# A change to a kernel

A Trainium2 kernel in raw Bass. Each change is traced through the code before it is run; then its result is given, and at the end why.

## The inputs

From the reference program:

~~~python
kernel_name = 'mk_cond_resid_d2_seqx_r4_969e3c'
~~~

The reference program's inputs, by name, type and shape:

~~~text
x: float32 [2, 1024, 256]
fside_Bx8_0: float32 [2, 8]
condB_sharedgateprob: float32 [2]
itok_B_0_2: int32 [2]
L0_cond_Wg: float32 [8, 256, 1024]
L0_cond_Wu: float32 [8, 256, 1024]
L0_cond_Wd: float32 [8, 1024, 256]
L0_cond_Sg: float32 [256, 1024]
L0_cond_Su: float32 [256, 1024]
L0_cond_Sd: float32 [1024, 256]
L1_cond_W1: float32 [256, 64]
L1_cond_b1: float32 [64]
L1_cond_v: float32 [64]
~~~

## The kernel

This version passes the check below. Parts that the changes do not touch are left out, as marked.

~~~python
from contextlib import ExitStack
import concourse.bass as bass
from concourse import mybir
F32 = mybir.dt.float32
F32R = mybir.dt.float32r
I32 = mybir.dt.int32
ALU = mybir.AluOpType
ACT = mybir.ActivationFunctionType
AX_X = mybir.AxisListType.X
P = 128
BANK = 512
NEG_INF = -1e30
def cond_resid_kernel(nc, x, fside, shared_gate, prompt_type, Wg, Wu, Wd, Sg, Su, Sd, W1, b1, v, out):
    B, S, D = x.shape
    E, _, F = Wg.shape
    A = W1.shape[1]
    KD = D // P
    NT = S // BANK
    NJ = S // P
    NEXP = E + 1
    TILES = 4
    STEPS = NEXP * F // (P * TILES)
    HALVES = F // (P * TILES)
    UNITS = TILES * NT
    UB = STEPS * UNITS
# ... lines 26 to 34 stand in the diff
    with ExitStack() as ctx:
        def sb(name, shape, dt=F32):
            return ctx.enter_context(nc.sbuf_tensor(name, shape, dt))
        def bank(name):
            return ctx.enter_context(nc.psum_tensor(name, [P, BANK], F32))
        def sem(name):
            return ctx.enter_context(nc.semaphore(name))
        x_nat = sb("x_nat", [P, B, NJ, D])
        xT = sb("xT", [P, B, KD, S])
        xT_hi = sb("xT_hi", [P, B, KD, S], F32R)
        xT_lo = sb("xT_lo", [P, B, KD, S], F32R)
        raw_gu = sb("raw_gu", [P, NSLOT, 2 * KD, SW])
        raw_d = sb("raw_d", [P, NSLOT, SLOT, D])
        wgu_hi = sb("wgu_hi", [P, TILES, 2 * KD, P], F32R)
        wgu_lo = sb("wgu_lo", [P, TILES, 2 * KD, P], F32R)
        wd_hi = sb("wd_hi", [P, TILES, D], F32R)
        wd_lo = sb("wd_lo", [P, TILES, D], F32R)
        gate_silu = sb("gate_silu", [P, 2, BANK])
        h = sb("h", [P, 2, BANK])
        h_hi = sb("h_hi", [P, HS, BANK], F32R)
        h_lo = sb("h_lo", [P, HS, BANK], F32R)
# ... lines 56 to 63 left out
        w_before = sb("w_before", [P, B])
        w_after = sb("w_after", [P, B])
        w_self = sb("w_self", [P, B])
        f_before = sb("f_before", [P, B])
        f_after = sb("f_after", [P, B])
        f_self = sb("f_self", [P, B])
        W1_sb = sb("W1_sb", [P, KD, A])
        b1_sb = sb("b1_sb", [A, 1])
        v_sb = sb("v_sb", [A, 1])
        v_rep = sb("v_rep", [A, P])
        ones = sb("ones", [P, P])
        zero = sb("zero", [P, 1])
        ident = sb("ident", [P, P])
        before = sb("before", [P, P])
        after = sb("after", [P, P])
# ... lines 79 to 82 left out
        blk_mask = sb("blk_mask", [NJ, B, S])
        cnt_rest = sb("cnt_rest", [P, B])
        cnt_slope = sb("cnt_slope", [P, B])
        cnt = sb("cnt", [P, B, NJ])
        attnT = sb("attnT", [A, B, S])
        score = sb("score", [P, B, S])
        score_self = sb("score_self", [P, B, S])
        max_before = sb("max_before", [P, B, S])
        qmax = sb("qmax", [P, B, S])
        score_col = sb("score_col", [P, B, NJ])
        blk_max = sb("blk_max", [P, B, NJ])
        blk_max_diag = sb("blk_max_diag", [NJ, B, NJ])
        blk_max_col = sb("blk_max_col", [NJ, B])
        e_blk = sb("e_blk", [P, B, NJ])
        e_diag = sb("e_diag", [P, B, NJ, NJ])
        carry = sb("carry", [NJ, B, S])
        blk_before, blk_after = (qmax[0:NJ, i, :].rearrange("i (j p) -> i j p", p=P) for i in range(2))
        probT = score_self[:].rearrange("p b (j q) -> p b j q", q=P)
        x1 = sb("x1", [P, B, NJ, XA])
        blk_sum = sb("blk_sum", [NJ, B, D + 1])
# ... lines 103 to 110 stand in the diff
        ones_ready = sem("ones_ready")
        ident_ready = sem("ident_ready")
        const_step = sem("const_step")
        gate_step = sem("gate_step")
        xT_done = sem("xT_done")
        xT_copied = sem("xT_copied")
        x_hi_done = sem("x_hi_done")
        x_split0 = sem("x_split0")
        x_hi1_done = sem("x_hi1_done")
        x_split1 = sem("x_split1")
        staged = [sem(f"staged{s}") for s in range(NSLOT)]
        gu_hi_done = sem("gu_hi_done")
        gu_split = sem("gu_split")
        d_hi_done = sem("d_hi_done")
        d_split = sem("d_split")
        gate_done = sem("gate_done")
        up_done = sem("up_done")
        silu_done = sem("silu_done")
        h_done = sem("h_done")
        h_hi_done = sem("h_hi_done")
        h_split = sem("h_split")
        down_done = sem("down_done")
        x1T_done = sem("x1T_done")
        attn_done = sem("attn_done")
        tanh_done = sem("tanh_done")
        x1_done = sem("x1_done")
# ... lines 137 to 143 stand in the diff
        e_done = sem("e_done")
        carry_arg = sem("carry_arg")
        carry_done = sem("carry_done")
# ... lines 147 to 171 stand in the diff
            def load_x(b, t):
                n = NJ // NT
                sp.dma_start(x_nat[:, b, t * n:(t + 1) * n, :], x_dram[b, t]).then_inc(x_loaded[b][t], 16)
            def load_slot(s, g, u, d, f0):
                for n, w in enumerate((g, u)):
                    sp.dma_start(raw_gu[:, s, n * KD:(n + 1) * KD, :],
                                 w[:, f0:f0 + SW].rearrange("(k p) f -> p k f", p=P)).then_inc(staged[s], 16)
                sp.dma_start(raw_d[:, s, :, :],
                             d[f0:f0 + SW, :].rearrange("(j p) d -> p j d", p=P)).then_inc(staged[s], 16)
            def load_expert(g, u, d, slot0, fresh=False):
# ... lines 182 to 195 left out
            with sp.Fori(1, E) as e:
                load_expert(Wg[e], Wu[e], Wd[e], e * per)
            load_expert(Sg, Su, Sd, E * per)
            with sp.Fori(0, E) as e:
                load_expert(Wg[e], Wu[e], Wd[e], e * per + NEXP * per)
            load_expert(Sg, Su, Sd, (NEXP + E) * per)
            for b in range(B):
                for t in range(NT):
                    n = NJ // NT
                    sp.wait_ge(out_done, b * NJ + (t + 1) * n)
                    sp.dma_start(out_dram[b, t], x_nat[:, b, t * n:(t + 1) * n, :]).then_inc(stored, 16)
            sp.wait_ge(stored, 16 * B * NT)
        @block.gpsimd
        def _(pool):
            steps = [0]
            def const(ins):
                steps[0] += 1
                ins.then_inc(const_step, 1)
                pool.wait_ge(const_step, steps[0])
            nc.gpsimd.memset(zero[:], 0.0).then_inc(ones_ready, 1)
            nc.gpsimd.memset(ones[:], 1.0).then_inc(ones_ready, 1)
            pool.wait_ge(ones_ready, 2)
            nc.gpsimd.affine_select(out=ident[:], in_=ones[:], compare_op=ALU.is_equal, fill=0.0, base=0,
                                    pattern=[[1, P]], channel_multiplier=-1).then_inc(ident_ready, 1)
            def split_tile(f, step, first=False):
                s, j = f // SLOT, f % SLOT
                n = step * TILES + f
                if j == 0:
                    pool.wait_ge(staged[s], (step + 1) * 3 * 16)
                gu = raw_gu[:, s, :, j * P:(j + 1) * P]
                if not first:
                    pool.wait_ge(up_done, (n - TILES + 1) * NT)
                nc.gpsimd.tensor_tensor(wgu_hi[:, f, :, :], gu,
                                        zero[:, 0:1].unsqueeze(2).broadcast_to([P, 2 * KD, P]), ALU.add).then_inc(gu_hi_done, 1)
                pool.wait_ge(gu_hi_done, n + 1)
                nc.gpsimd.tensor_tensor(wgu_lo[:, f, :, :], gu, wgu_hi[:, f, :, :].bitcast(F32),
                                        ALU.subtract).then_inc(gu_split, 1)
                if not first:
                    pool.wait_ge(down_done, (n - TILES + 1) * NT)
                nc.gpsimd.tensor_tensor(wd_hi[:, f, :], raw_d[:, s, j, :], zero[:, 0:1].broadcast_to([P, D]),
                                        ALU.add).then_inc(d_hi_done, 1)
                pool.wait_ge(d_hi_done, n + 1)
                nc.gpsimd.tensor_tensor(wd_lo[:, f, :], raw_d[:, s, j, :], wd_hi[:, f, :].bitcast(F32),
                                        ALU.subtract).then_inc(d_split, 1)
            for f in range(TILES):
                split_tile(f, 0, first=True)
            pool.wait_ge(xT_copied, 2 * KD * NT)
            for k in range(KD):
                for t in range(NT):
                    half = slice(t * BANK, (t + 1) * BANK)
                    nc.gpsimd.tensor_copy(xT_hi[:, 1, k, half], xT[:, 1, k, half]).then_inc(x_hi1_done, 1)
# ... lines 247 to 259 stand in the diff
                                              pattern=[[sign, NJ], [0, P]], channel_multiplier=-sign))
            const(nc.gpsimd.affine_select(out=eye[:], in_=ones[:, 0:NJ * NJ].rearrange("p (i j) -> p i j", j=NJ),
                                          compare_op=ALU.is_equal, fill=0.0, base=0,
                                          pattern=[[1, NJ], [-1, NJ]], channel_multiplier=0))
# ... lines 264 to 269 stand in the diff
            const(nc.gpsimd.tensor_scalar(is_pre[:], ptype[:], 0.0, None, ALU.is_equal))
            const(nc.gpsimd.tensor_scalar(is_post[:], ptype[:], 1.0, None, ALU.is_equal))
            const(nc.gpsimd.tensor_scalar(w_before[:], is_post[:], -1.0, 1.0, ALU.mult, ALU.add))
            const(nc.gpsimd.tensor_scalar(w_after[:], is_pre[:], -1.0, 1.0, ALU.mult, ALU.add))
            const(nc.gpsimd.tensor_tensor(w_self[:], is_pre[:], is_post[:], ALU.add))
            for flag, w in ((f_before, w_before), (f_after, w_after), (f_self, w_self)):
                const(nc.gpsimd.tensor_scalar(flag[:], w[:], 1.0, -NEG_INF, ALU.subtract, ALU.mult))
            const(nc.gpsimd.tensor_tensor(cnt_slope[:], w_before[:], w_after[:], ALU.subtract))
# ... lines 278 to 283 stand in the diff
                const(nc.gpsimd.tensor_scalar(mask[:, b, :], ident[:], w_self[:, one], None, ALU.mult))
# ... lines 285 to 304 stand in the diff
                                        ALU.subtract).then_inc(carry_arg, 1)
        @block.scalar
        def _(act):
            act.dma_start(probs[:], fside.unsqueeze(0).broadcast_to([P, B, E])).then_inc(gates_loaded, 16)
            act.dma_start(sg[:], shared_gate.unsqueeze(0).broadcast_to([P, B])).then_inc(gates_loaded, 16)
            act.dma_start(ptype_i[:], prompt_type.unsqueeze(0).broadcast_to([P, B])).then_inc(l1_loaded, 16)
            act.dma_start(W1_sb[:], W1.rearrange("(k p) a -> p k a", p=P)).then_inc(l1_loaded, 16)
            act.dma_start(b1_sb[:], b1.unsqueeze(1)).then_inc(l1_loaded, 16)
            act.dma_start(v_sb[:], v.unsqueeze(1)).then_inc(l1_loaded, 16)
            for b in range(B):
                for t in range(NT):
                    for k in range(KD):
# ... lines 317 to 371 stand in the diff
            nc.vector.tensor_scalar(sg_rest[:], sg[:], -1.0, 1.0, ALU.mult, ALU.add).then_inc(gate_step, 1)
            dve.wait_ge(gate_step, 1)
            for b in range(B):
                for n in range(HALVES):
                    nc.vector.tensor_scalar(gates[:, b, 0:E, n], probs[:, b, :], sg_rest[:, b:b + 1], None,
                                            ALU.mult).then_inc(gate_step, 1)
                    nc.vector.tensor_copy(gates[:, b, E:NEXP, n], sg[:, b:b + 1]).then_inc(gate_step, 1)
            gate_of = gates[:].rearrange("p b e n -> p (b e n)")
            for t in range(NT):
                for k in range(KD):
                    n = t * KD + k + 1
                    half = slice(t * BANK, (t + 1) * BANK)
                    dve.wait_ge(xT_copied, n)
                    nc.vector.tensor_copy(xT_hi[:, 0, k, half], xT[:, 0, k, half]).then_inc(x_hi_done, 1)
                    dve.wait_ge(x_hi_done, n)
# ... lines 387 to 475 stand in the diff
                n = NJ // NT
                for t in range(NT):
                    pe.wait_ge(x_loaded[b][t], 16)
                    for k in range(KD):
                        if b:
                            pe.wait_ge(xT_copied, ((b - 1) * NT + t) * KD + k + 1)
                        for j in range(n):
                            last = nc.tensor.transpose(acc[k][t][:, j * P:(j + 1) * P],
                                                       x_nat[:, b, t * n + j, k * P:(k + 1) * P], ident[:])
                        last.then_inc(xT_done, 1)
            def three_pass(ps, w_hi, w_lo, a_hi, a_lo, start, stop):
# ... lines 487 to 504 stand in the diff
                    pe.wait_ge(d_split, step * TILES + (f + 1))
# ... lines 506 to 623 stand in the diff
    import numpy as np
    import concourse.bacc as bacc
    from concourse.bass_utils import run_bass_kernel_spmd
    nc = bacc.Bacc("TRN2", target_bir_lowering=False, num_devices=1)
    arrays, args = {}, []
    for name in _INS:
        a = np.ascontiguousarray(inputs[name])
        arrays[f"in_{name}"] = a
        args.append(nc.dram_tensor(f"in_{name}", a.shape, mybir.dt.from_np(a.dtype), kind="ExternalInput").ap())
    args.append(nc.dram_tensor("out_x", inputs["x"].shape, F32, kind="ExternalOutput").ap())
    cond_resid_kernel(nc, *args)
    return run_bass_kernel_spmd(nc, [arrays], core_ids=[0]).results[0]["out_x"]
~~~

## The check

Each version is built for the chip and then run in the instruction-level simulator with its race detector on. The run must end, and the outputs must be finite and agree with the reference within bounds. A version can fail by a data race, a semaphore race, a deadlock, NaN or inf, wrong values, a read of memory that it has not written, or a refusal by the build. The simulator fills memory that was never written with NaN and refuses most reads of bytes that still belong to an earlier tile.

## Change 1, to the kernel above

~~~diff
--- before.py
+++ after.py
@@ -26,9 +26,11 @@
     SLOT = 2
     NSLOT = TILES // SLOT
     SW = SLOT * P
-    HS = 4
     LAG = 2
+    HS = LAG
+    LAST = UNITS + UNITS // 2
     JB = BANK // D
+    NB = NJ // JB
     XA = D + 4
     x_dram = x.rearrange("b (h j p) d -> b h p j d", p=P, j=NJ // NT)
     out_dram = out.rearrange("b (h j p) d -> b h p j d", p=P, j=NJ // NT)
@@ -103,8 +105,9 @@
         den = sb("den", [P, B, NJ])
         rden = sb("rden", [P, B, NJ])
         acc = [[bank(f"acc{d}{t}") for t in range(NT)] for d in range(KD)]
-        gate_ps = [bank(f"gate{i}") for i in range(2)]
-        up_ps = [bank(f"up{i}") for i in range(2)]
+        gate_ps = bank("gate_ps")
+        up_ps = bank("up_ps")
+        spare = [bank(f"spare{i}") for i in range(2)]
         x_loaded = [[sem(f"x_loaded{b}{t}") for t in range(NT)] for b in range(B)]
         gates_loaded = sem("gates_loaded")
         l1_loaded = sem("l1_loaded")
@@ -137,7 +140,7 @@
         x1_copied = sem("x1_copied")
         score_done = sem("score_done")
         score_copied = sem("score_copied")
-        self_done = sem("self_done")
+        self_copied = sem("self_copied")
         col_done = sem("col_done")
         col_copied = sem("col_copied")
         dve_l1 = sem("dve_l1")
@@ -147,25 +150,28 @@
         prob_done = sem("prob_done")
         sum_done = sem("sum_done")
         sum_copied = sem("sum_copied")
-        den_done = sem("den_done")
         pool_done = sem("pool_done")
         out_done = sem("out_done")
         stored = sem("stored")
+        MAXIMA = ("before0", "after0", "before", "after", "max1", "qmax", "parg")
+        BLOCKS = ("blkmax", "diag", "blkcol", "earg")
         DVE_L1 = {}
-        for b in range(B):
-            for s in ("before0", "before", "after0", "after", "max1", "qmax", "parg", "blkmax", "diag", "blkcol", "earg"):
-                DVE_L1[s, b] = len(DVE_L1) + 1
-        for b in range(B):
-            for s in ("ediag", "den", "rden"):
-                DVE_L1[s, b] = len(DVE_L1) + 1
+        def dve_steps(b, *names):
+            for name in names:
+                DVE_L1[name, b] = len(DVE_L1) + 1
+        HEAD = NB
+        dve_steps(0, *MAXIMA, *BLOCKS, "ediag")
+        dve_steps(0, *(f"{x}{j}" for j in range(HEAD) for x in ("den", "rden")))
+        dve_steps(1, *BLOCKS, *MAXIMA[:4], "ediag", *MAXIMA[4:])
+        dve_steps(0, *(f"{x}{j}" for j in range(HEAD, NJ) for x in ("den", "rden")))
+        dve_steps(1, *(f"{x}{j}" for j in range(NJ) for x in ("den", "rden")))
         CONST_STEPS = 2 + 4 + 1 + 2 + 1 + 1 + 6 + 3 + 3 + B * (2 + 4 + 3 + 2)
-        ATTN = [gate_ps[0], up_ps[0]]
-        X1 = [gate_ps[1], up_ps[1]]
-        SCORE = [[acc[b][t] for t in range(NT)] for b in range(B)]
-        COL = [ATTN[b][:, 0:NJ] for b in range(B)]
-        DEN = [ATTN[b][:, NJ:2 * NJ] for b in range(B)]
-        SUM = [X1[b][0:NJ, 0:D + 1] for b in range(B)]
-        POOLED = [acc[d][t] for d in range(KD) for t in range(NT)]
+        ATTN = spare
+        X1 = [spare[1], spare[0]]
+        SCORE = [spare, [gate_ps, up_ps]]
+        COL = spare[0][:, 0:NJ]
+        SUM = [ps[0:NJ, 0:D + 1] for ps in (gate_ps, up_ps)]
+        POOLED = [acc[d][t] for t in range(NT) for d in range(KD)]
         block = ctx.enter_context(nc.Block())
         @block.sync
         def _(sp):
@@ -247,13 +253,14 @@
                     pool.wait_ge(x_hi1_done, k * NT + t + 1)
                     nc.gpsimd.tensor_tensor(xT_lo[:, 1, k, half], xT[:, 1, k, half],
                                             xT_hi[:, 1, k, half].bitcast(F32), ALU.subtract).then_inc(x_split1, 1)
-            with pool.Fori(1, 2) as step:
-                for f in range(TILES):
-                    split_tile(f, step)
+            def split_steps(first, end):
+                with pool.Fori(first, end) as step:
+                    for f in range(TILES):
+                        split_tile(f, step)
+            split_steps(1, 2)
             for m, sign in ((before, 1), (after, -1)):
-                nc.gpsimd.affine_select(out=m[:], in_=ones[:], compare_op=ALU.is_gt, fill=0.0, base=0,
-                                        pattern=[[sign, P]], channel_multiplier=-sign).then_inc(const_step, 1)
-                steps[0] += 1
+                const(nc.gpsimd.affine_select(out=m[:], in_=ones[:], compare_op=ALU.is_gt, fill=0.0, base=0,
+                                              pattern=[[sign, P]], channel_multiplier=-sign))
             for m, sign in ((blk_before, 1), (blk_after, -1)):
                 const(nc.gpsimd.memset(m, 1.0))
                 const(nc.gpsimd.affine_select(out=m, in_=m, compare_op=ALU.is_gt, fill=0.0, base=0,
@@ -264,6 +271,7 @@
             const(nc.gpsimd.iota(pos_i[:], pattern=[[P, NJ]], base=0, channel_multiplier=1))
             const(nc.gpsimd.tensor_copy(pos[:], pos_i[:]))
             const(nc.gpsimd.memset(x1[:, :, :, D:XA], 1.0))
+            split_steps(2, 3)
             pool.wait_ge(l1_loaded, 4 * 16)
             const(nc.gpsimd.tensor_scalar(v_rep[:], ones[0:A, :], v_sb[:, 0:1], None, ALU.mult))
             const(nc.gpsimd.tensor_copy(ptype[:], ptype_i[:]))
@@ -278,6 +286,7 @@
             const(nc.gpsimd.tensor_scalar(cnt_rest[:], w_after[:], float(S - 1), None, ALU.mult))
             const(nc.gpsimd.tensor_tensor(cnt_rest[:], cnt_rest[:], w_self[:], ALU.add))
             for b in range(B):
+                split_steps(3 + b, 4 + b)
                 one = slice(b, b + 1)
                 const(nc.gpsimd.tensor_scalar(cnt[:, b, :], pos[:], cnt_slope[:, one], cnt_rest[:, one],
                                               ALU.mult, ALU.add))
@@ -285,20 +294,15 @@
                 for m, w in ((before, w_before), (after, w_after)):
                     const(nc.gpsimd.tensor_scalar(probT[:, b, 0, :], m[:], w[:, one], None, ALU.mult))
                     const(nc.gpsimd.tensor_tensor(mask[:, b, :], mask[:, b, :], probT[:, b, 0, :], ALU.add))
-                const(nc.gpsimd.tensor_scalar(blk_mask[:, b], blk_before.rearrange("i j p -> i (j p)"), w_before[0:NJ, one], None, ALU.mult))
+                const(nc.gpsimd.tensor_scalar(blk_mask[:, b], blk_before.rearrange("i j p -> i (j p)"),
+                                              w_before[0:NJ, one], None, ALU.mult))
                 const(nc.gpsimd.tensor_scalar(carry[:, b], blk_after.rearrange("i j p -> i (j p)"),
                                               w_after[0:NJ, one], None, ALU.mult))
                 const(nc.gpsimd.tensor_tensor(blk_mask[:, b], blk_mask[:, b], carry[:, b], ALU.add))
                 for m in (mask[:, b], blk_mask[:, b]):
                     const(nc.gpsimd.tensor_scalar(m, m, 1.0, -NEG_INF, ALU.subtract, ALU.mult))
             assert steps[0] == CONST_STEPS
-            with pool.Fori(2, B * STEPS) as step:
-                for f in range(TILES):
-                    split_tile(f, step)
-            for b in range(B):
-                pool.wait_ge(score_copied, NT * (b + 1))
-                nc.gpsimd.tensor_scalar(score_self[:, b, :], score[:, b, :], f_self[:, b:b + 1], None,
-                                        ALU.add).then_inc(self_done, 1)
+            split_steps(3 + B, B * STEPS)
             for b in range(B):
                 pool.wait_ge(dve_l1, DVE_L1["qmax", b])
                 nc.gpsimd.tensor_tensor(carry[:, b], blk_mask[:, b], qmax[0:NJ, b, :],
@@ -317,55 +321,78 @@
                         act.wait_ge(xT_done, (b * NT + t) * KD + k + 1)
                         nc.scalar.activation(xT[:, b, k, t * BANK:(t + 1) * BANK], acc[k][t][:],
                                              ACT.Copy).then_inc(xT_copied, 1)
-            with act.Fori(0, B * STEPS) as step:
-                for u in range(UNITS):
-                    act.wait_ge(gate_done, step * UNITS + (u + 1))
-                    nc.scalar.activation(gate_silu[:, u % 2, :], gate_ps[u % 2][:], ACT.Silu).then_inc(silu_done, 1)
+            def silu(u, step):
+                act.wait_ge(gate_done, step * UNITS + (u + 1))
+                nc.scalar.activation(gate_silu[:, u % 2, :], gate_ps[:], ACT.Silu).then_inc(silu_done, 1)
             def tanh(b):
                 for t in range(NT):
                     act.wait_ge(attn_done, b * NT + t + 1)
                     nc.scalar.activation(attnT[:, b, t * BANK:(t + 1) * BANK], ATTN[t][0:A, :], ACT.Tanh,
                                          bias=b1_sb[:, 0:1]).then_inc(tanh_done, 1)
-            def copy_x1(b):
-                for n in range(NJ // JB):
-                    act.wait_ge(x1_done, b * (NJ // JB) + n + 1)
+            def copy_score(b):
+                for t in range(NT):
+                    half = slice(t * BANK, (t + 1) * BANK)
+                    act.wait_ge(score_done, b * NT + t + 1)
+                    nc.scalar.activation(score[:, b, half], SCORE[b][t][:], ACT.Copy).then_inc(score_copied, 1)
+                for t in range(NT):
+                    half = slice(t * BANK, (t + 1) * BANK)
+                    nc.scalar.activation(score_self[:, b, half], SCORE[b][t][:], ACT.Identity,
+                                         bias=f_self[:, b:b + 1]).then_inc(self_copied, 1)
+            def copy_col(b):
+                act.wait_ge(col_done, b + 1)
+                nc.scalar.activation(score_col[:, b, :], COL, ACT.Copy).then_inc(col_copied, 1)
+            def copy_x1(b, *banks):
+                for n in banks:
+                    act.wait_ge(x1_done, b * NB + n + 1)
                     nc.scalar.activation(x1[:, b, n * JB:(n + 1) * JB, 0:D],
                                          X1[n % 2][:].rearrange("p (j d) -> p j d", d=D),
                                          ACT.Copy).then_inc(x1_copied, 1)
-            def copy_score(b):
-                for t in range(NT):
-                    act.wait_ge(score_done, b * NT + t + 1)
-                    nc.scalar.activation(score[:, b, t * BANK:(t + 1) * BANK], SCORE[b][t][:],
-                                         ACT.Copy).then_inc(score_copied, 1)
-            def copy_col(b):
-                act.wait_ge(col_done, b + 1)
-                nc.scalar.activation(score_col[:, b, :], COL[b], ACT.Copy).then_inc(col_copied, 1)
-            def exps(b):
+            def exp_blocks(b):
                 act.wait_ge(dve_l1, DVE_L1["earg", b])
                 nc.scalar.activation(e_blk[:, b, :], e_blk[:, b, :], ACT.Exp).then_inc(e_done, 1)
+            def copy_sum(b):
+                act.wait_ge(sum_done, b + 1)
+                nc.scalar.activation(blk_sum[:, b, :], SUM[b], ACT.Copy).then_inc(sum_copied, 1)
+            def exp_carry(b):
                 act.wait_ge(carry_arg, b + 1)
+                act.wait_ge(dve_l1, DVE_L1["blkcol", b])
                 nc.scalar.activation(carry[:, b, :], carry[:, b, :], ACT.Exp,
                                      bias=blk_max_col[:, b:b + 1]).then_inc(carry_done, 1)
+            def exp_probs(b):
                 act.wait_ge(dve_l1, DVE_L1["parg", b])
                 act.wait_ge(col_copied, b + 1)
                 for j in range(NJ):
                     nc.scalar.activation(probT[:, b, j, :], probT[:, b, j, :], ACT.Exp,
                                          bias=score_col[:, b, j:j + 1]).then_inc(prob_done, 1)
-            def copy_sum(b):
-                act.wait_ge(sum_done, b + 1)
-                nc.scalar.activation(blk_sum[:, b, :], SUM[b], ACT.Copy).then_inc(sum_copied, 1)
-            tanh(0)
-            copy_x1(0)
+            with act.Fori(0, B * STEPS - 2) as step:
+                for u in range(UNITS):
+                    silu(u, step)
+            for n in range(2 * UNITS):
+                silu(n % UNITS, B * STEPS - 2 + n // UNITS)
+                k = n - (2 * UNITS - LAST)
+                if k == 0:
+                    tanh(0)
+                elif k == 1:
+                    copy_score(0)
+                elif k == 2:
+                    copy_col(0)
+                elif k == 3:
+                    copy_x1(0, 0, 1)
+                elif k == 4:
+                    copy_x1(0, 2, 3)
+            exp_blocks(0)
+            exp_carry(0)
+            exp_probs(0)
+            copy_sum(0)
             tanh(1)
-            copy_score(0)
-            copy_x1(1)
             copy_score(1)
-            copy_col(0)
+            copy_x1(1, 0)
             copy_col(1)
-            exps(0)
-            copy_sum(0)
-            exps(1)
+            copy_x1(1, 1, 2, 3)
+            exp_blocks(1)
             copy_sum(1)
+            exp_carry(1)
+            exp_probs(1)
         @block.vector
         def _(dve):
             dve.wait_ge(gates_loaded, 2 * 16)
@@ -387,89 +414,131 @@
                     nc.vector.tensor_tensor(xT_lo[:, 0, k, half], xT[:, 0, k, half],
                                             xT_hi[:, 0, k, half].bitcast(F32), ALU.subtract).then_inc(x_split0, 1)
             dve.wait_ge(gate_step, 1 + 2 * B * HALVES)
-            for b in range(B):
-                with dve.Fori(b * STEPS, (b + 1) * STEPS) as step:
-                    for u in range(UNITS):
-                        n = step * UNITS + (u + 1)
-                        i, s = u % 2, u % HS
-                        dve.wait_ge(silu_done, n)
-                        dve.wait_ge(up_done, n)
-                        nc.vector.scalar_tensor_tensor(out=h[:, i, :], in0=gate_silu[:, i, :],
-                                                       scalar=gate_of[:, bass.ds(step, 1)], in1=up_ps[i][:],
-                                                       op0=ALU.mult, op1=ALU.mult).then_inc(h_done, 1)
-                        dve.wait_ge(h_done, n)
-                        nc.vector.tensor_copy(h_hi[:, s, :], h[:, i, :]).then_inc(h_hi_done, 1)
-                        dve.wait_ge(h_hi_done, n)
-                        nc.vector.tensor_tensor(h_lo[:, s, :], h[:, i, :], h_hi[:, s, :].bitcast(F32),
-                                                ALU.subtract).then_inc(h_split, 1)
+            def hidden(u, step):
+                n = step * UNITS + (u + 1)
+                i, s = u % 2, u % HS
+                dve.wait_ge(silu_done, n)
+                dve.wait_ge(up_done, n)
+                nc.vector.scalar_tensor_tensor(out=h[:, i, :], in0=gate_silu[:, i, :],
+                                               scalar=gate_of[:, bass.ds(step, 1)], in1=up_ps[:],
+                                               op0=ALU.mult, op1=ALU.mult).then_inc(h_done, 1)
+                dve.wait_ge(h_done, n)
+                nc.vector.tensor_copy(h_hi[:, s, :], h[:, i, :]).then_inc(h_hi_done, 1)
+                dve.wait_ge(h_hi_done, n)
+                nc.vector.tensor_tensor(h_lo[:, s, :], h[:, i, :], h_hi[:, s, :].bitcast(F32),
+                                        ALU.subtract).then_inc(h_split, 1)
+            def residual(b):
                 dve.wait_ge(down_done, (b + 1) * UB)
                 for t in range(NT):
                     for k in range(KD):
                         half = slice(t * BANK, (t + 1) * BANK)
                         nc.vector.tensor_tensor(xT[:, b, k, half], acc[k][t][:], xT[:, b, k, half],
                                                 ALU.add).then_inc(x1T_done, 1)
+            counted = [0]
             def step_done(name, b, ins):
+                counted[0] += 1
+                assert DVE_L1[name, b] == counted[0]
                 ins.then_inc(dve_l1, 1)
-                return DVE_L1[name, b]
             def after_step(name, b):
                 dve.wait_ge(dve_l1, DVE_L1[name, b])
-            def maxima(b):
-                one = slice(b, b + 1)
+            def max_ends(b):
+                step_done("before0", b, nc.vector.memset(max_before[:, b, 0:1], NEG_INF))
+                step_done("after0", b, nc.vector.memset(qmax[:, b, S - 1:S], NEG_INF))
+            def max_scan_before(b):
                 sc = score[:, b, :]
-                step_done("before0", b, nc.vector.memset(max_before[:, b, 0:1], NEG_INF))
                 dve.wait_ge(score_copied, NT * (b + 1))
                 step_done("before", b, nc.vector.tensor_tensor_scan(
                     max_before[:, b, 1:S], sc[:, 0:S - 1], sc[:, 0:S - 1], NEG_INF, ALU.max, ALU.max))
-                step_done("after0", b, nc.vector.memset(qmax[:, b, S - 1:S], NEG_INF))
+            def max_scan_after(b):
+                sc = score[:, b, :]
                 step_done("after", b, nc.vector.tensor_tensor_scan(
                     qmax[:, b, S - 2::-1], sc[:, S - 1:0:-1], sc[:, S - 1:0:-1], NEG_INF, ALU.max, ALU.max))
+            def max_join_before(b):
                 after_step("before", b)
-                dve.wait_ge(self_done, b + 1)
-                dve.wait_ge(const_step, CONST_STEPS)
+                dve.wait_ge(self_copied, NT * (b + 1))
                 step_done("max1", b, nc.vector.scalar_tensor_tensor(
-                    out=score_self[:, b, :], in0=max_before[:, b, :], scalar=f_before[:, one],
+                    out=score_self[:, b, :], in0=max_before[:, b, :], scalar=f_before[:, b:b + 1],
                     in1=score_self[:, b, :], op0=ALU.add, op1=ALU.max))
+            def max_join_after(b):
                 after_step("max1", b)
                 step_done("qmax", b, nc.vector.scalar_tensor_tensor(
-                    out=qmax[:, b, :], in0=qmax[:, b, :], scalar=f_after[:, one],
+                    out=qmax[:, b, :], in0=qmax[:, b, :], scalar=f_after[:, b:b + 1],
                     in1=score_self[:, b, :], op0=ALU.add, op1=ALU.max))
+            def prob_args(b):
                 after_step("qmax", b)
                 step_done("parg", b, nc.vector.tensor_tensor(
                     probT[:, b], mask[:, b, :].unsqueeze(1).broadcast_to([P, NJ, P]),
                     qmax[:, b, :].rearrange("p (j q) -> p j q", q=P), ALU.subtract))
+            def block_maxima(b):
+                dve.wait_ge(score_copied, NT * (b + 1))
                 step_done("blkmax", b, nc.vector.tensor_reduce(
-                    blk_max[:, b, :], sc.rearrange("p (j l) -> p j l", l=P), AX_X, ALU.max))
+                    blk_max[:, b, :], score[:, b, :].rearrange("p (j l) -> p j l", l=P), AX_X, ALU.max))
                 after_step("blkmax", b)
                 step_done("diag", b, nc.vector.tensor_tensor(
                     blk_max_diag[:, b, :], blk_max[0:NJ, b, :], ident[0:NJ, 0:NJ], ALU.mult))
                 after_step("diag", b)
                 step_done("blkcol", b, nc.vector.tensor_reduce(
-                    blk_max_col[:, one], blk_max_diag[:, b, :], AX_X, ALU.add))
+                    blk_max_col[:, b:b + 1], blk_max_diag[:, b, :], AX_X, ALU.add))
                 dve.wait_ge(col_copied, b + 1)
                 step_done("earg", b, nc.vector.tensor_tensor(
                     e_blk[:, b, :], score_col[:, b, :], blk_max[:, b, :], ALU.subtract))
-            def weights(b):
+            def block_weights(b):
                 dve.wait_ge(e_done, b + 1)
                 step_done("ediag", b, nc.vector.tensor_tensor(
                     e_diag[:, b], e_blk[:, b, :].unsqueeze(2).broadcast_to([P, NJ, NJ]), eye[:], ALU.mult))
-            def finish(b):
-                dve.wait_ge(den_done, b + 1)
-                step_done("den", b, nc.vector.tensor_tensor(den[:, b, :], DEN[b], cnt[:, b, :], ALU.mult))
-                after_step("den", b)
-                step_done("rden", b, nc.vector.reciprocal(rden[:, b, :], den[:, b, :]))
-                after_step("rden", b)
-                for j in range(NJ):
-                    dve.wait_ge(pool_done, b * NJ // JB + j // JB + 1)
-                    nc.vector.scalar_tensor_tensor(
-                        out=x_nat[:, b, j, :], in0=POOLED[j // JB][:, j % JB * D:(j % JB + 1) * D],
-                        scalar=rden[:, b, j:j + 1], in1=x1[:, b, j, 0:D], op0=ALU.mult,
-                        op1=ALU.add).then_inc(out_done, 1)
-            maxima(0)
-            maxima(1)
-            weights(0)
-            finish(0)
-            weights(1)
-            finish(1)
+            def finish(b, blocks):
+                for j in blocks:
+                    ps = POOLED[j % len(POOLED)]
+                    dve.wait_ge(pool_done, b * NJ + j + 1)
+                    step_done(f"den{j}", b, nc.vector.tensor_tensor(den[:, b, j:j + 1], ps[:, D:D + 1],
+                                                                    cnt[:, b, j:j + 1], ALU.mult))
+                    after_step(f"den{j}", b)
+                    step_done(f"rden{j}", b, nc.vector.reciprocal(rden[:, b, j:j + 1], den[:, b, j:j + 1]))
+                    after_step(f"rden{j}", b)
+                    nc.vector.scalar_tensor_tensor(out=x_nat[:, b, j, :], in0=ps[:, 0:D],
+                                                   scalar=rden[:, b, j:j + 1], in1=x1[:, b, j, 0:D],
+                                                   op0=ALU.mult, op1=ALU.add).then_inc(out_done, 1)
+            with dve.Fori(0, STEPS) as step:
+                for u in range(UNITS):
+                    hidden(u, step)
+            hidden(0, STEPS)
+            residual(0)
+            for u in range(1, UNITS):
+                hidden(u, STEPS)
+            with dve.Fori(STEPS + 1, B * STEPS - 2) as step:
+                for u in range(UNITS):
+                    hidden(u, step)
+            dve.wait_ge(const_step, CONST_STEPS)
+            for n in range(2 * UNITS):
+                hidden(n % UNITS, B * STEPS - 2 + n // UNITS)
+                k = n - (2 * UNITS - LAST)
+                if k == 1:
+                    max_ends(0)
+                elif k == 2:
+                    max_scan_before(0)
+                elif k == 3:
+                    max_scan_after(0)
+                elif k == 4:
+                    max_join_before(0)
+                elif k == 5:
+                    max_join_after(0)
+                elif k == 6:
+                    prob_args(0)
+                elif k == 7:
+                    block_maxima(0)
+            block_weights(0)
+            residual(1)
+            finish(0, range(HEAD))
+            block_maxima(1)
+            max_ends(1)
+            max_scan_before(1)
+            max_scan_after(1)
+            block_weights(1)
+            max_join_before(1)
+            max_join_after(1)
+            prob_args(1)
+            finish(0, range(HEAD, NJ))
+            finish(1, range(NJ))
         @block.tensor
         def _(pe):
             def transpose_x(b):
@@ -487,18 +556,25 @@
                 nc.tensor.matmul(ps, w_hi, a_hi, start=start, stop=False)
                 nc.tensor.matmul(ps, w_hi, a_lo, start=False, stop=False)
                 return nc.tensor.matmul(ps, w_lo, a_hi, start=False, stop=stop)
-            def gate_up(b, u, step):
+            def project(ps, w0, b, u, first=False):
                 f, t = u // NT, u % NT
                 half = slice(t * BANK, (t + 1) * BANK)
-                if t == 0:
-                    pe.wait_ge(gu_split, step * TILES + (f + 1))
-                if not (isinstance(step, int) and step * UNITS + u < 2):
-                    pe.wait_ge(h_done, step * UNITS + (u - 1))
-                for ps, w0, done in ((gate_ps[u % 2], 0, gate_done), (up_ps[u % 2], KD, up_done)):
-                    for k in range(KD):
-                        last = three_pass(ps[:], wgu_hi[:, f, w0 + k, :], wgu_lo[:, f, w0 + k, :],
-                                          xT_hi[:, b, k, half], xT_lo[:, b, k, half], k == 0, k == KD - 1)
-                    last.then_inc(done, 1)
+                for k in range(KD):
+                    if first:
+                        pe.wait_ge(x_split0, k + 1)
+                    mm = three_pass(ps[:], wgu_hi[:, f, w0 + k, :], wgu_lo[:, f, w0 + k, :],
+                                    xT_hi[:, b, k, half], xT_lo[:, b, k, half], k == 0, k == KD - 1)
+                return mm
+            def gate(b, u, step, first=False):
+                if u % NT == 0:
+                    pe.wait_ge(gu_split, step * TILES + (u // NT + 1))
+                if not first:
+                    pe.wait_ge(silu_done, step * UNITS + u)
+                project(gate_ps, 0, b, u, first).then_inc(gate_done, 1)
+            def up(b, u, step, first=False):
+                if not first:
+                    pe.wait_ge(h_done, step * UNITS + u)
+                project(up_ps, KD, b, u).then_inc(up_done, 1)
             def down(u, step, start=False, stop=False):
                 f, t = u // NT, u % NT
                 if t == 0:
@@ -506,118 +582,125 @@
                 pe.wait_ge(h_split, step * UNITS + (u + 1))
                 for d in range(KD):
                     cols = slice(d * P, (d + 1) * P)
-                    last = three_pass(acc[d][t][:], wd_hi[:, f, cols], wd_lo[:, f, cols],
-                                      h_hi[:, u % HS, :], h_lo[:, u % HS, :], start, stop)
-                last.then_inc(down_done, 1)
-            pe.wait_ge(ident_ready, 1)
-            transpose_x(0)
-            for b in range(B):
-                s0 = b * STEPS
-                if b == 0:
-                    pe.wait_ge(x_split0, KD)
-                    gate_up(0, 0, 0)
-                    transpose_x(1)
-                    pe.wait_ge(x_split0, KD * NT)
-                    gate_up(0, 1, 0)
-                    pe.wait_ge(xT_copied, B * KD * NT)
-                gate_up(b, 2, s0)
-                if b:
-                    pe.wait_ge(x1T_done, b * KD * NT)
-                down(0, s0, start=True)
-                gate_up(b, 3, s0)
-                down(1, s0, start=True)
-                with pe.Fori(s0, s0 + STEPS - 1) as step:
-                    for u in range(LAG + 2, UNITS):
-                        gate_up(b, u, step)
-                        down(u - LAG, step)
-                    for u in range(LAG):
-                        gate_up(b, u, step + 1)
-                        down(UNITS - LAG + u, step)
-                    for u in range(LAG, LAG + 2):
-                        gate_up(b, u, step + 1)
-                        down(u - LAG, step + 1)
-                last = s0 + STEPS - 1
-                for u in range(LAG + 2, UNITS):
-                    gate_up(b, u, last)
-                    down(u - LAG, last)
-                if b + 1 < B:
-                    pe.wait_ge(x_split1, KD * NT)
-                    for u in range(LAG):
-                        gate_up(b + 1, u, last + 1)
-                        down(UNITS - LAG + u, last, stop=True)
+                    mm = three_pass(acc[d][t][:], wd_hi[:, f, cols], wd_lo[:, f, cols],
+                                    h_hi[:, u % HS, :], h_lo[:, u % HS, :], start, stop)
+                mm.then_inc(down_done, 1)
+            def unit(b, u, step):
+                gate(b, u, step)
+                down((u - LAG) % UNITS, step if u >= LAG else step - 1)
+                up(b, u, step)
             def attn(b):
                 for t in range(NT):
-                    if b:
-                        pe.wait_ge(tanh_done, (b - 1) * NT + t + 1)
                     for k in range(KD):
                         mm = nc.tensor.matmul(ATTN[t][0:A, :], W1_sb[:, k, :],
                                               xT[:, b, k, t * BANK:(t + 1) * BANK], start=k == 0, stop=k == KD - 1)
                     mm.then_inc(attn_done, 1)
-            def transpose_x1(b):
-                for n in range(NJ // JB):
-                    g = b * (NJ // JB) + n
-                    if g >= 2:
-                        pe.wait_ge(x1_copied, g - 1)
+            def score_row(b):
+                for t in range(NT):
+                    pe.wait_ge(tanh_done, b * NT + t + 1)
+                    nc.tensor.matmul(SCORE[b][t][:], v_rep[:], attnT[:, b, t * BANK:(t + 1) * BANK],
+                                     start=True, stop=True).then_inc(score_done, 1)
+            def score_cols(b):
+                for j in range(NJ):
+                    mm = nc.tensor.matmul(COL[:, j:j + 1], attnT[:, b, j * P:(j + 1) * P], v_sb[:, 0:1],
+                                          start=True, stop=True)
+                mm.then_inc(col_done, 1)
+            def transpose_x1(b, *banks):
+                for n in banks:
+                    if n >= 2:
+                        pe.wait_ge(x1_copied, b * NB + n - 1)
                     for j in range(JB):
                         for k in range(KD):
                             tok = (n * JB + j) * P
                             mm = nc.tensor.transpose(X1[n % 2][:, j * D + k * P:j * D + (k + 1) * P],
                                                      xT[:, b, k, tok:tok + P], ident[:])
                     mm.then_inc(x1_done, 1)
-            def score_row(b):
-                for t in range(NT):
-                    pe.wait_ge(tanh_done, b * NT + t + 1)
-                    nc.tensor.matmul(SCORE[b][t][:], v_rep[:], attnT[:, b, t * BANK:(t + 1) * BANK],
-                                     start=True, stop=True).then_inc(score_done, 1)
-            def score_cols(b):
-                for j in range(NJ):
-                    mm = nc.tensor.matmul(COL[b][:, j:j + 1], attnT[:, b, j * P:(j + 1) * P], v_sb[:, 0:1],
-                                          start=True, stop=True)
-                mm.then_inc(col_done, 1)
             def block_sums(b):
                 pe.wait_ge(dve_l1, DVE_L1["ediag", b])
-                pe.wait_ge(x1_copied, (NJ // JB) * (b + 1))
+                pe.wait_ge(x1_copied, NB * (b + 1))
                 for j in range(NJ):
                     mm = nc.tensor.matmul(SUM[b], e_diag[:, b, j, :], x1[:, b, j, 0:D + 1],
                                           start=j == 0, stop=j == NJ - 1)
                 mm.then_inc(sum_done, 1)
-            def pooled(b):
-                pe.wait_ge(prob_done, NJ * (b + 1))
+            def pooled(b, blocks):
                 pe.wait_ge(sum_copied, b + 1)
                 pe.wait_ge(carry_done, b + 1)
-                for j in range(NJ):
-                    nc.tensor.matmul(DEN[b][:, j:j + 1], probT[:, b, j, :], x1[:, b, j, D:D + 1],
-                                     start=True, stop=False)
-                    mm = nc.tensor.matmul(DEN[b][:, j:j + 1], carry[:, b, j * P:(j + 1) * P], blk_sum[:, b, D:D + 1],
-                                          start=False, stop=True)
-                mm.then_inc(den_done, 1)
-                for j in range(NJ):
-                    if b and j % JB == 0:
-                        pe.wait_ge(out_done, (b - 1) * NJ + j + JB)
-                    ps = POOLED[j // JB][:, j % JB * D:(j % JB + 1) * D]
-                    nc.tensor.matmul(ps, probT[:, b, j, :], x1[:, b, j, 0:D], start=True, stop=False)
-                    mm = nc.tensor.matmul(ps, carry[:, b, j * P:(j + 1) * P], blk_sum[:, b, 0:D],
-                                          start=False, stop=True)
-                    if j % JB == JB - 1:
-                        mm.then_inc(pool_done, 1)
+                for j in blocks:
+                    n = b * NJ + j
+                    if n >= len(POOLED):
+                        pe.wait_ge(out_done, n - len(POOLED) + 1)
+                    pe.wait_ge(prob_done, n + 1)
+                    ps = POOLED[j % len(POOLED)][:, 0:D + 1]
+                    nc.tensor.matmul(ps, probT[:, b, j, :], x1[:, b, j, 0:D + 1], start=True, stop=False)
+                    nc.tensor.matmul(ps, carry[:, b, j * P:(j + 1) * P], blk_sum[:, b, :],
+                                     start=False, stop=True).then_inc(pool_done, 1)
+            pe.wait_ge(ident_ready, 1)
+            transpose_x(0)
+            gate(0, 0, 0, first=True)
+            up(0, 0, 0, first=True)
+            transpose_x(1)
+            pe.wait_ge(x_split0, KD * NT)
+            gate(0, 1, 0)
+            up(0, 1, 0)
+            for b in range(B):
+                s0 = b * STEPS
+                for u in range(LAG, 2 * LAG):
+                    gate(b, u, s0)
+                    if b == 0:
+                        pe.wait_ge(xT_copied, B * KD * NT)
+                    else:
+                        pe.wait_ge(x1T_done, KD * (u - LAG + 1))
+                    down(u - LAG, s0, start=True)
+                    up(b, u, s0)
+                steps = STEPS - 1 if b + 1 < B else STEPS - 2
+                with pe.Fori(s0, s0 + steps) as step:
+                    for u in range(2 * LAG, UNITS):
+                        unit(b, u, step)
+                    for u in range(2 * LAG):
+                        unit(b, u, step + 1)
+                if b + 1 < B:
+                    last = s0 + STEPS - 1
+                    for u in range(2 * LAG, UNITS):
+                        unit(b, u, last)
+                    pe.wait_ge(x_split1, KD * NT)
+                    for u in range(LAG):
+                        gate(b + 1, u, last + 1)
+                        down(UNITS - LAG + u, last, stop=True)
+                        up(b + 1, u, last + 1)
             pe.wait_ge(const_step, CONST_STEPS)
-            pe.wait_ge(h_done, B * UB - 1)
-            attn(0)
-            for u in range(UNITS - LAG, UNITS):
-                down(u, B * STEPS - 1, stop=True)
-            transpose_x1(0)
+            for k in range(LAST):
+                n = B * UB - LAST + k
+                unit(1, n % UNITS, n // UNITS)
+                if k == 0:
+                    attn(0)
+                elif k == 1:
+                    score_row(0)
+                elif k == 2:
+                    pe.wait_ge(score_copied, NT)
+                    pe.wait_ge(self_copied, NT)
+                    score_cols(0)
+                elif k == 3:
+                    pe.wait_ge(col_copied, 1)
+                    transpose_x1(0, 0, 1)
+                elif k == 4:
+                    transpose_x1(0, 2, 3)
+            down(UNITS - 2, B * STEPS - 1, stop=True)
+            block_sums(0)
+            down(UNITS - 1, B * STEPS - 1, stop=True)
             pe.wait_ge(x1T_done, B * KD * NT)
             attn(1)
-            score_row(0)
-            transpose_x1(1)
+            pooled(0, range(2))
             score_row(1)
-            score_cols(0)
+            transpose_x1(1, 0)
             score_cols(1)
-            pe.wait_ge(score_copied, B * NT)
-            block_sums(0)
-            pooled(0)
+            pooled(0, range(2, HEAD))
+            pe.wait_ge(col_copied, 2)
+            transpose_x1(1, 1, 2, 3)
+            pooled(0, range(HEAD, NJ - 2))
+            pe.wait_ge(self_copied, B * NT)
             block_sums(1)
-            pooled(1)
+            pooled(0, range(NJ - 2, NJ))
+            pooled(1, range(NJ))
 _INS = ["x", "fside_Bx8_0", "condB_sharedgateprob", "itok_B_0_2", "L0_cond_Wg", "L0_cond_Wu", "L0_cond_Wd",
         "L0_cond_Sg", "L0_cond_Su", "L0_cond_Sd", "L1_cond_W1", "L1_cond_b1", "L1_cond_v"]
 def kernel(**inputs):
~~~

### Trace

1. Hunks in order.
 - Constants: HS drops from 4 to LAG=2; LAST and NB are added.
 - PSUM: two gate and two up banks become one `gate_ps`, one `up_ps` and `spare[0..1]`.
 - Semaphores: `self_done` becomes `self_copied`; `den_done` goes.
 - `DVE_L1` is renumbered; ATTN, X1, SCORE, COL, SUM and POOLED are remapped.
 - Pool: weight splits are interleaved with the constants; its score_self add is removed.
 - ACT: silu helper, layer-1 work between the last silus, score_self through a bias.
 - DVE: hidden/residual helpers, interleaved maxima, per-block den/rden.
 - PE: gate, down, up per unit, and a new tail.

2. Sizes. The code gives B=2. `copy_x1(0, 2, 3)` implies NB=4, and `DVE_L1` and POOLED fit NT=2, KD=2, D=256, S=1024, NJ=8, JB=2. UNITS=8, LAST=12. Let N=16·STEPS be the unit count. PSUM: 4 acc + 1 + 1 + 2 = 8 banks, exactly full. SBUF shrinks with HS. `ps[:, 0:D+1]` is 257 fp32, inside one bank.

3. Does the PE emit each unit once? b=0: units 0,1, then 2,3, then the loop runs 4..7 of step and 0..3 of step+1 for steps 0..STEPS-2, then 4..7 of the last, then b=1's 0,1. b=1: 2,3, then a loop of STEPS-2 trips ending with unit 3 of step 2·STEPS-2. N-12 is unit 4 of that step, so 12 units finish it. `unit` gives down(6) and down(7) of step-1 for u=0,1. ACT: 2·STEPS-2 steps plus 16 units. DVE: STEPS steps, unit 0, units 1..7, a loop from STEPS+1 to 2·STEPS-3, then 16. All agree.

4. Single buffers. gate(n) waits `silu_done` ≥ n, so unit n-1 has been read from gate_ps. up(n) waits `h_done` ≥ n, so up_ps is free. silu(n) overwrites gate_silu slot n%2, last read by hidden(n-2); gate(n) follows up(n-1), which waited h_done ≥ n-1. Closed.

5. Is h_hi with two slots overwritten too early? hidden(n) waits `up_done` ≥ n+1, and up(n) is issued after down(n-2), the last reader of slot n%2. The Trainium skill's TensorE page states that MATMULs complete in program order. The order gate, down, up closes this at depth 2. down(n-2) waits h_split ≥ n-1, and up(n-2) is already behind it, so no cycle.

6. Start. gate(0,0) waits x_split0 of 1 then 2, matching the DVE's t-outer, k-inner order. transpose_x(1) is issued before gate(0,1), which needs silu 0; ACT reaches that silu after its eight xT copies. The first down waits `xT_copied` 8, freeing acc.

7. Batch boundary. DVE runs hidden(0,STEPS), then residual(0) waits down_done UB. PE needs h_done of only that unit for up(1,1), and down(7,last) sits before it. The new starts wait x1T_done 2 (both t=0 banks), then 4. hidden(1) comes after residual, and PE's down(0) needs only hidden(0). No cycle.

8. Pool. Tile n waits up_done and down_done (n-3)·2, both covering the old tile's units; gate precedes up. Constants run between steps 1 and 5 and need only l1_loaded. PE asks for CONST_STEPS before unit N-12, with at least 18 steps in total, and nothing in the constants needs that unit. The two masks now wait through `const`, which still adds one each, so the count is unchanged.

9. Temporaries: blk_before lies in qmax and probT in score_self. DVE waits CONST_STEPS before `max_ends(0)`. ACT has no such wait before writing score_self or reading f_self and b1_sb. Is that a race? PE waited CONST_STEPS before attn(0), and ACT waits attn_done and score_done. Closed through PE.

10. DVE_L1 order. Issue: before0, after0, before, after, max1, qmax, parg, blkmax, diag, blkcol, earg, ediag, den0..rden3; then b=1 blocks, four maxima, ediag, max1, qmax, parg; den4..rden7 for b=0; then b=1. The tables match, so the assert holds. "before"=3 covers before0=1; "max1"=5 covers after0=2 and after=4.

11. Spare banks for b=0. attn(0) writes both; score_row waits tanh 1 and 2. score_cols waits score_copied 2 and self_copied 2. transpose banks 0,1 (spare1, spare0) wait col_copied 1; banks 2,3 wait x1_copied 1 and 2. Each ACT reader sits after the matching silu, and each PE producer before the next gate, so ACT and PE never wait on each other's later work.

12. block_sums(0) puts SUM[0] in gate_ps without waiting for the last silu. Its ediag wait implies e_done 1, which ACT issues after silu N-1, and hidden(N-1) also waited that silu. It precedes down(N-1), yet needs no down. residual(1) follows, so no deadlock.

13. Tail for b=1. attn(1) reuses the spares after x1_copied 4. pooled(0,0..1) uses acc after x1T_done 8 and waits sum_copied 1, so score_row(1) may write gate_ps; up_ps is free through the DVE's order. transpose(1,0) takes spare1 and score_cols spare0, both after tanh 4. Bank 1 waits col_copied 2; banks 2,3 wait x1_copied 5 and 6. SUM[1] in up_ps follows self_copied 4. All closed.

14. Late cycles. pooled(0,4..5) needs out_done 1,2 from finish(0,0..3), which needs pool_done 1..4, already issued. DVE's ediag(1) needs e_done 2, so ACT needs x1_done 8, issued before pooled(0,4..5). block_sums(1) then needs ediag(1), ahead of finish(0,4..7). pooled(1,0) waits out_done 5, bank 0's previous reader. carry(1) needs qmax(1), also ahead of finish. It drains.

15. Values. den is column D of the same group, with x1 column D = 1.0 and blk_sum column D. Identity plus f_self equals the removed add. Each start=True clears has_written in a bank where no other group is open; COL's single-matmul groups do not accumulate.

16. Operands: `hidden` with an integer step passes `bass.ds` an integer, which only selects a gate column; nothing printed forbids it. ACT and DVE read PSUM; the Pool does not.

17. Forecast: the riskiest access is the depth-2 h_hi/h_lo overwrite, closed by up(n)'s position after down(n-2) and the DVE's up_done wait. No open fault remains; the version should pass.

Verdict before the run: it passes the check (chance of passing: 88 in 100).

### Result

The version passed the check.

## Why change 1 passed

A near version deadlocked:

~~~text
DeadlockException: Deadlock detected!
simulate(): machine quiescent with 42 timeline(s) still parked — deadlock:
  core 0 I-1225: parked on SemWait { wait: SyncWait { sync_type: semaphore, id: 138, ant_name: Some("col_copied"), wait_mode: sem_ge_imm, wait_value: Some(2), wait_reg: None }, receive_overhead_ns: 7 }
  core 0 I-2417: parked on SemWait { wait: SyncWait { sync_type: semaphore, id: 138, ant_name: Some("col_copied"), wait_mode: sem_ge_imm, wait_value: Some(2), wait_reg: None }, receive_overhead_ns: 29 }
[cut]
~~~

From that version to this one:

~~~diff
--- before.py
+++ after.py
@@ -387,7 +387,7 @@
             tanh(1)
             copy_score(1)
-            copy_x1(1, 0, 1)
+            copy_x1(1, 0)
             copy_col(1)
-            copy_x1(1, 2, 3)
+            copy_x1(1, 1, 2, 3)
             exp_blocks(1)
             copy_sum(1)
~~~

The easiest place to break was batch 1's tail on shared bank `spare[0]`. `COL = spare[0][:, 0:NJ]`, and `X1 = [spare[1], spare[0]]` puts odd transpose banks there too. The PE therefore issues `transpose_x1(1, 0)`, `score_cols(1)` and `pooled(0, range(2, HEAD))`, then `pe.wait_ge(col_copied, 2)` before `transpose_x1(1, 1, 2, 3)`.

The scalar queue matches: `copy_x1(1, 0)` needs `x1_done` 5, which bank 0 supplies. `copy_col(1)` then raises `col_copied` to 2, and only afterwards does `copy_x1(1, 1, 2, 3)` need 6, 7 and 8. `pooled(0, range(2, HEAD))` adds no cycle: blocks 2 and 3 need no `out_done`.

The near version had `copy_x1(1, 0, 1)` before `copy_col(1)`. Its bank 1 copy waits for `x1_done` 6, which the PE supplies only after `col_copied` 2, which sits behind that copy. The message shows two instructions, I-1225 and I-2417, parked on `col_copied` ≥ 2. They are likely the PE wait and the vector wait before `earg` in `block_maxima(1)`; the message names no engine. The scalar wait on `x1_done` is not in the uncut part.

The deciding rule comes from the code: each queue's waits must be satisfiable in the order issued.

The trace in hindsight. The forecast was right. Steps 13 and 14 came closest to deciding it: step 13 has "Bank 1 waits col_copied 2" and step 14 has "ACT needs x1_done 8, issued before pooled(0,4..5)". Neither places `copy_col(1)` between `copy_x1(1, 0)` and `copy_x1(1, 1, 2, 3)`, the order that keeps the pair from a cycle, so that closure was incomplete. The "at least 18 steps" of step 8 rests on E = 8, and step 2 infers its shapes. The pass settles the doubt over the tail's wait cycles in the simulator; it settles nothing about a chip.

To carry over. When a change makes one PSUM bank serve two purposes in turn, write the producer's and the copier's queues side by side and check that the copy that frees the bank stands before the copy of what is next written there.
